# A change to a kernel

A Trainium2 kernel in raw Bass. Each change is traced through the code before it is run; then its result is given, and at the end why.

## The inputs

The reference program's inputs, by name, type and shape:

~~~text
x: float32 [1250, 512]
src: int32 [40000]
dst: int32 [40000]
edge_weight1: float32 [40000, 1]
L0_gnn_eps: float32 [4]
L0_gnn_We: float32 [4, 1, 512]
L0_gnn_be: float32 [4, 512]
L0_gnn_W1: float32 [4, 512, 512]
L0_gnn_b1: float32 [4, 512]
L0_gnn_gamma: float32 [4, 512]
L0_gnn_beta: float32 [4, 512]
L0_gnn_W2: float32 [4, 512, 512]
L0_gnn_b2: float32 [4, 512]
~~~

## The kernel

This version passes the check below. Parts that the changes do not touch are left out, as marked.

~~~python
import itertools
import numpy as np
import concourse.bass as bass
from concourse import mybir
from contextlib import ExitStack
def gnn_layers(nc, x_pad, src_t, src_late, dst_t, w_t, We, be, W1, W2, b2, vectors, eps, out):
    fp32 = mybir.dt.float32
    bf16 = mybir.dt.bfloat16
    fp32r = mybir.dt.float32r
    i32 = mybir.dt.int32
    ALU = mybir.AluOpType
    ACT = mybir.ActivationFunctionType
    P = 128
    L, D, _ = W1.shape
    C = D // P
    N = out.shape[0]
    BLOCKS = x_pad.shape[0] // P
# ... lines 18 to 23 left out
    HALF = P // 2
    T = -(-EDGES // P)
    LAST = T - (BLOCKS - 1) * STEP
    assert T_PAD == BLOCKS * STEP and STEP * P == P * EDGES // N
    QUADS = STEP // 4
# ... lines 29 to 35 stand in the diff
    def quads_of(pair, runs, tiles, sizes):
        window = [sum(j >= first for first in runs[1:]) for j in range(tiles)]
        turns = sorted(range(tiles), key=lambda j: (j - runs[window[j]], j))
        ends = np.cumsum(sizes)
        return [[(pair * PAIR + 4 * q + k, pair * PAIR + j, window[j]) for k, j in enumerate(turns[end - size:end])]
                for q, (size, end) in enumerate(zip(sizes, ends))]
# ... lines 42 to 46 left out
    SHORT_RUNS = [-(-SHORT * g // WINDOWS) for g in range(WINDOWS)]
# ... lines 48 to 64 left out
    PE_TILES = [[(i, q) for i in range(BLOCKS) for q in pe_quads(l, i)] for l in range(L)]
    BY_TILE = sorted((STEPS[i][q][-1][1], i % 2, i, q) for i, q in PE_TILES[-1])
    COLUMNS = {(i, q): k for k, (_, _, i, q) in enumerate(BY_TILE)}
    assert all(place in COLUMNS for tiles in PE_TILES for place in tiles)
# ... lines 69 to 74 left out
    EARLY_COLUMNS, GROUP_COLUMNS = {}, []
    for _, slots in EARLY:
        first = len(COLUMNS) + len(EARLY_COLUMNS)
        for slot in sorted(slots):
            EARLY_COLUMNS[slot] = len(COLUMNS) + len(EARLY_COLUMNS)
        GROUP_COLUMNS.append((first, first + len(slots)))
# ... lines 81 to 114 left out
    with ctx:
        def sb(name, shape, dt=fp32):
            return ctx.enter_context(nc.sbuf_tensor(name, shape, dt))
        def sem(name):
            return ctx.enter_context(nc.semaphore(name))
# ... lines 120 to 130 left out
        W1_sb = sb("W1_sb", [P, C, D])
        W2_sb = rows[:, W2_SLOT:W2_SLOT + C, :]
        b2_bc = sb("b2_bc", [P, D])
        be_bc = sb("be_bc", [P, D])
        We_bc = sb("We_bc", [P, D])
        pair_sb = sb("pair_sb", [P, 2, D])
        carry = sb("carry", [P, D])
        u = sb("u", [P, D])
        uT = sb("uT", [P, C, P])
# ... lines 140 to 166 left out
        ident = sb("ident", [P, P])
        place = sb("place", [P, 3, P + PLACED])
# ... lines 169 to 178 left out
        vec = sb("vec", [P, 3, C])
# ... lines 180 to 182 left out
        mv = sb("mv", [P, C, 2])
        eps_col = sb("eps_col", [P, 1])
        std = sb("std", [P, C])
# ... lines 186 to 192 stand in the diff
        ln_std = sb("ln_std", [P, BLOCKS])
        ln_rstd = sb("ln_rstd", [P, BLOCKS])
        src_one = sb("src_one", [P, 1], i32)
# ... lines 196 to 200 left out
        We_ps = pb("We_ps", [P, D])
        pair_ps = [pb(f"pair_ps{h}", [P, D]) for h in range(2)]
        uT_ps = pb("uT_ps", [P, C, P])
        h_ps = pb("h_ps", [P, C, P])
        y_ps = [pb(f"y_ps{b}", [P, D]) for b in range(3)]
        cols_ps = y_ps[2][:, P:2 * P]
        node_ps = y_ps[2][:, 2 * P:2 * P + BLOCKS]
        base_ps = h_ps[:, :, :].rearrange("p c n -> p (c n)")[:, 0:T_PAD]
        be_ps = uT_ps[:, :, :].rearrange("p c n -> p (c n)")
        w_ps = h_ps[:, 0, 0:6]
        w_sum_ps = h_ps[:, 0, 8:11]
        def place0(i, n=PLACED):
            return place[:, i % 3, 0:n]
        def place1(i, a, z):
            return place[:, i % 3, P + a:P + z]
# ... lines 216 to 235 left out
        w_sum_ready = sem("w_sum_ready")
# ... lines 237 to 262 left out
        vectors_loaded = sem("vectors_loaded")
        W1_loaded = sem("W1_loaded")
# ... lines 265 to 267 left out
        quad_summed = [sem(f"quad_summed{q}") for q in range(QUADS)]
        onehot_ready = sem("onehot_ready")
        pair_copied = [sem(f"pair_copied{h}") for h in range(2)]
        carry_copied = sem("carry_copied")
        eps_ready = sem("eps_ready")
# ... lines 273 to 278 stand in the diff
        h_part_summed = sem("h_part_summed")
        h_part_copied = sem("h_part_copied")
        stats_done = sem("stats_done")
        var_ready = sem("var_ready")
        std_ready = sem("std_ready")
# ... lines 284 to 289 stand in the diff
        y_added = sem("y_added")
        x_updated = sem("x_updated")
        half_summed = sem("half_summed")
# ... lines 293 to 305 left out
        slow_cleared = sem("slow_cleared")
        slow_u = sem("slow_u")
        def y_stage(b):
            return rows[:, b, :]
        def table_stage(b):
            return rows[:, STEP // 2 + b, :]
        def last_h(c):
            return [h_ps[:, 0, :], pair_ps[0][:, 0:P], pair_ps[1][:, 0:P], uT_ps[:, 0, :]][c]
        SLOW_SUMS = 8
        def real_rows(b):
            lo = MARGIN if b == 0 else 0
            hi = TAIL if b == BLOCKS - 1 else P
# ... lines 318 to 325 left out
        VECTORS, ADDED = 16 * 2, 16 * 2
# ... lines 327 to 329 left out
        spread_banks = [y_ps[0], y_ps[1], pair_ps[0]]
# ... lines 331 to 333 left out
        HALVES = [slice(0, D // 2), slice(D // 2, D)]
        def y_half(h):
            return y_ps[(BLOCKS - 1 + h) % 3][:, HALVES[h]]
        GROUPS = [slice(0, 1), slice(1, 2), slice(2, C)]
        LAG = 4
        AHEAD = 3
        HR_ORDER = [(m, c) for g in GROUPS for m in range(AHEAD) for c in range(C)[g]]
        HR_ORDER += [(m, c) for m in range(AHEAD, BLOCKS) for c in range(C)]
        def hi_part(k):
            b = ORDER[k]
            nc.scalar.copy(table_parts[:, 0, b, :], table_stage(b)).then_inc(hi_ready, 1)
        def lo_part(engine, ops, k, n, ready):
            b = ORDER[k]
            engine.wait_ge(hi_ready, n + k + 1)
            ops.tensor_tensor(table_parts[:, 1, b, :], table_stage(b), table_parts[:, 0, b, :],
                              ALU.subtract).then_inc(ready, 1)
# ... lines 350 to 352 left out
        def _(sp):
# ... lines 354 to 356 left out
            sp.dma_start(be_bc[:, :], be[0:1, :].to_broadcast([P, D])).then_inc(be_loaded, 16)
            sp.dma_start(We_bc[:, :], We[0:1, :].to_broadcast([P, D])).then_inc(We_loaded, 16)
# ... lines 359 to 362 left out
            def write_block(k, part=slice(0, D)):
# ... lines 364 to 366 left out
            def load_vectors(l):
                sp.dma_start(eps_cur[:, :], eps[l:l + 1, :].to_broadcast([P, 1])).then_inc(vectors_loaded, 16)
                sp.dma_start(vec[:, :, :], vectors[l:l + 1, :, :, :].rearrange("o p v c -> p (o v) c")).then_inc(vectors_loaded, 16)
            def load_W1(l):
                sp.dma_start(W1_sb[:, :, :], W1[l:l + 1, :, :].rearrange("o (c p) d -> p (o c) d", p=P)).then_inc(W1_loaded, 16)
# ... lines 372 to 375 left out
            for l in range(L):
# ... lines 377 to 381 left out
                sp.wait_ge(quad_summed[7], BLOCKS * l + 3)
                sp.dma_start(b2_bc[:, :], b2[l:l + 1, :].to_broadcast([P, D])).then_inc(added_loaded, 16)
                sp.dma_start(be_bc[:, :], be[l + 1:l + 2, :].to_broadcast([P, D])).then_inc(added_loaded, 16)
                sp.wait_ge(quad_summed[7], BLOCKS * (l + 1))
                for c in range(C):
                    if c:
                        sp.wait_ge(quad_summed[c - 1], BLOCKS * (l + 1) + 1)
                    sp.dma_start(W2_sb[:, c, :], W2[l, c * P:(c + 1) * P, :]).then_inc(W2_loaded, 16)
                sp.wait_ge(bn_ready, len(GROUPS) * (l + 1))
# ... lines 391 to 398 left out
                else:
                    sp.dma_start(We_bc[:, :], We[l + 1:l + 2, :].to_broadcast([P, D])).then_inc(We_loaded, 16)
# ... lines 401 to 414 left out
        def _(pool):
# ... lines 416 to 442 left out
            def gather_early(l):
                pool.wait_ge(zero_written, 16)
                pool.wait_ge(early_src_ready, 1)
                for q in EARLY_QUADS:
                    pool.wait_ge(quad_summed[q], BLOCKS * l + 1)
# ... lines 448 to 459 left out
            with pool.If(slow == 0):
                for l in range(L):
# ... lines 462 to 464 left out
                    for i in range(BLOCKS):
                        for q in range(QUADS):
# ... lines 467 to 470 left out
                            pool.wait_ge(quad_summed[q], BLOCKS * l + i + 1)
# ... lines 472 to 485 left out
        def _(act):
            def keep_consts():
                nc.scalar.copy(cols_ps, cols[:, 0:P])
                nc.scalar.copy(node_ps, node[:, :]).then_inc(consts_ready, 1)
# ... lines 490 to 494 left out
            nc.scalar.copy(We_ps[:, :], We_bc[:, :]).then_inc(We_ready, 1)
            act.wait_ge(src_turned, 1)
            nc.scalar.copy(src_rows, y_ps[1][0:ALL_COLUMNS, 0:P]).then_inc(src_rows_ready, 1)
            def keep_spread(m):
                act.wait_ge(src_spread, m + 1)
                k, z = SPREAD[m]
                to = src_bc[:, k:z, :] if k < len(COLUMNS) else early_bc(k - len(COLUMNS), z - len(COLUMNS))
# ... lines 502 to 508 left out
            def next_w(b):
                act.wait_ge(w_copied, 2 * b)
                nc.scalar.copy(pair_w[:, 2, :], pair_w[:, 1, :]).then_inc(w_shifted, 1)
# ... lines 512 to 522 left out
            def scale_u(n, i):
                act.wait_ge(block_summed, n + 1)
                nc.scalar.activation(u[:, :], x_now[:, i, :], ACT.Identity, scale=eps1[:, 0:1]).then_inc(u_scaled, 1)
            def slow_scale_u(n, i):
                act.wait_ge(block_summed, n + 1)
                nc.scalar.copy(w_sum_cur[:, :], w_sum[:, bass.ds(i, 1)])
                nc.scalar.activation(u[:, :], x_now[:, bass.ds(i, 1), :].rearrange("p o d -> p (o d)"),
                                     ACT.Identity, scale=eps1[:, 0:1]).then_inc(u_scaled, 1)
            def copy_pair(h, n, summed, value):
                act.wait_ge(block_summed, n + 1)
                act.wait_ge(summed, value)
                nc.scalar.copy(pair_sb[:, h, :], pair_ps[h][:, :]).then_inc(pair_copied[h], 1)
            def finish_block(n):
                act.wait_ge(block_summed, n + 2)
                act.wait_ge(h_summed, n + 1)
                nc.scalar.copy(uT[:, :, :], uT_ps[:, :, :]).then_inc(uT_copied, 1)
            def finish_h(n, i):
                act.wait_ge(h_summed, n + 2)
                at = P * i + GUARD - MARGIN
                for c in range(C):
                    last = nc.scalar.activation(hT[:, c, at:at + P], h_ps[:, c, :], ACT.Identity,
                                                bias=vec[:, 0, c:c + 1])
                last.then_inc(h_copied, 1)
            def slow_finish_h(n, i):
                act.wait_ge(h_summed, n + 2)
                for c in range(C):
                    last = nc.scalar.activation(
                        hT[:, c:c + 1, bass.ds(P * i + GUARD - MARGIN, P)].rearrange("p o n -> p (o n)"),
                        h_ps[:, c, :], ACT.Identity, bias=vec[:, 0, c:c + 1])
                last.then_inc(h_copied, 1)
            act.wait_ge(flag_ready, 1)
            slow = act.value_load(flag[0:1, 0:1], min_val=0, max_val=1)
            def layer_begins(l):
                act.wait_ge(vectors_loaded, VECTORS * (l + 1))
                nc.scalar.activation(eps1[:, :], eps_cur[:, :], ACT.Identity, bias=1.0).then_inc(eps_ready, 1)
                act.wait_ge(eps_ready, l + 1)
            def edges(l):
                for i in range(BLOCKS):
                    n = BLOCKS * l + i
                    if 0 < i:
                        copy_pair(1, n - 1, quad_summed[7], n + 1)
# ... lines 564 to 568 left out
                    if 0 < i:
                        finish_block(n - 1)
                        nc.scalar.copy(carry[:, :], pair_sb[:, 1, :]).then_inc(carry_copied, 1)
                    scale_u(n, i)
# ... lines 573 to 580 stand in the diff
                act.wait_ge(src_loaded, 16)
                act.wait_ge(negw_ready, 1)
                with act.Fori(0, T) as t:
                    act.wait_ge(slow_done, T * l + t + 1)
                    nc.scalar.copy(src_one[:, :], src_all[:, bass.ds(t, 1)])
                    nc.scalar.copy(row_one[:, :], row_all[:, bass.ds(t, 1)])
                    nc.scalar.copy(negw_one[:, :], negw_all[:, bass.ds(t, 1)]).then_inc(slow_cols, 1)
                with act.Fori(0, BLOCKS) as i:
                    n = BLOCKS * l + i
                    slow_scale_u(n, i)
                    finish_block(n)
                    slow_finish_h(n, i)
            def dense(l):
                def std_of(g):
                    f = GROUPS[g]
                    act.wait_ge(var_ready, C * l + f.stop)
                    nc.scalar.activation(std[:, f], mv[:, f, 1], ACT.Sqrt, bias=eps_col[:, 0:1]).then_inc(std_ready, 1)
                def bn_relu(b, c):
                    at = GUARD - MARGIN + P * b
                    nc.scalar.activation(hT[:, c, at:at + P], hT[:, c, at:at + P], ACT.Relu,
                                         bias=bn_bias[:, c:c + 1], scale=bn_scale[:, c:c + 1]).then_inc(hr_ready, 1)
                def bn_relus(m):
                    for k, (place, c) in enumerate(HR_ORDER):
                        if place == m or m == 0 and place < AHEAD:
                            if k == 0:
# ... lines 606 to 611 stand in the diff
                            bn_relu(ORDER[place], c)
                def prepare_layer():
                    act.wait_ge(We_loaded, 16 * (l + 2))
                    nc.scalar.copy(We_ps[:, :], We_bc[:, :]).then_inc(We_ready, 1)
# ... lines 616 to 659 left out
        def _(dve):
# ... lines 661 to 673 left out
            nc.vector.tensor_scalar(src_padded[:, :], src_all[:, 0:STEP], float(MARGIN), None,
                                    ALU.add).then_inc(src_padded_ready, 1)
            dve.wait_ge(dst_loaded, 16)
            then_wait(nc.vector.tensor_scalar(row_all[:, :], dst_all[:, :], float(MARGIN), None, ALU.add))
            dve.sem_inc(row_ready, 1)
            dve.wait_ge(iotas, 1)
            then_wait(nc.vector.tensor_tensor(rest[:, :], row_all[:, :], starts[:, :], ALU.subtract))
            then_wait(nc.vector.tensor_scalar(local_all[:, :], rest[:, :], 0.0, None, ALU.is_lt))
            then_wait(nc.vector.scalar_tensor_tensor(rest[:, :], rest[:, :], float(PLACED - 1), local_all[:, :],
# ... lines 683 to 685 left out
            def window_begins(a, z, run):
                first = base_ps[:, a:z].rearrange("p (r k) -> p r k", k=run)[:, :, 0:1]
# ... lines 688 to 696 left out
            then_wait(nc.vector.scalar_tensor_tensor(rest[:, :], local_all[:, :], 0.0, rest[:, :], ALU.is_lt, ALU.add))
            nc.vector.scalar_tensor_tensor(rest[:, :], local_all[:, :], float(WIN - 1), rest[:, :],
                                           ALU.is_gt, ALU.add, accum_out=bad[:, :]).then_inc(bad_counted, 1)
# ... lines 700 to 718 left out
            def add_early(l, e):
# ... lines 720 to 722 left out
                nc.vector.tensor_tensor(rows[:, slot, :], early_bank(e), rows[:, slot, :],
                                        ALU.add).then_inc(early_added, 1)
            def make_early_src():
                first = len(COLUMNS)
# ... lines 727 to 732 left out
                nc.vector.scalar_tensor_tensor(early_rest[:, :], src_cols[:, first:], float(P * (BLOCKS - 1) - MARGIN),
                                               early_rest[:, :], ALU.is_lt, ALU.mult).then_inc(early_chain, 1)
# ... lines 735 to 752 left out
            then_wait(nc.vector.tensor_scalar(ok[:, :], pair_ps[1][:, 0:1], 0.0, None, ALU.is_equal))
# ... lines 754 to 760 left out
            for g, at in enumerate(windows):
                nc.vector.tensor_scalar(target[at, 0:2 * BLOCKS - 1], base_ps[at, RUNS[g]:whole:PAIR],
                                        place_in[at, 0:1], None, ALU.add)
                first = whole + SHORT_RUNS[g]
# ... lines 765 to 767 left out
            then_wait(nc.vector.tensor_tensor(target[:, :], target[:, :], starts[:, 0:T_PAD:PAIR], ALU.subtract))
# ... lines 769 to 778 left out
            then_wait(nc.vector.tensor_scalar(negw_all[:, :], w_all[:, :], -1.0, None, ALU.mult))
            dve.sem_inc(negw_ready, 1)
            dve.wait_ge(be_loaded, 16)
            for k, b in enumerate(ORDER):
                dve.wait_ge(x_loaded[b // 2], 16)
                nc.vector.tensor_tensor(table_stage(b), x_now[:, b, :], be_bc[:, :], ALU.add).then_inc(staged, 1)
# ... lines 785 to 791 left out
            def split_w(b):
                left = negw_all[:, STEP * b:STEP * (b + 1)]
                for k in range(3):
                    then_wait(nc.vector.tensor_copy(w_parts_cur[:, :, k], left))
                    if k < 2:
                        then_wait(nc.vector.tensor_tensor(w_rest[:, :], left, w_parts_cur[:, :, k], ALU.subtract))
                        left = w_rest[:, :]
            def messages(q, l, i):
                dve.wait_ge(landed[q], landed_count(q, l, i))
                if l == 0 and i == 0 and q in FROM_X:
                    for slot, tile, _ in STEPS[i][q]:
                        if tile not in ON_PE[l][i]:
                            last = nc.vector.tensor_tensor(rows[:, slot, :], be_ps, rows[:, slot, :], ALU.add)
                    last.then_inc(be_added, 1)
                    dve.wait_ge(be_added, FROM_X.index(q) + 1)
                for slot, tile, _ in STEPS[i][q]:
                    t = STEP * i + tile
                    We_of, row = We_ps[:, :], rows[:, slot, :]
                    if tile in ON_PE[l][i]:
                        k = PE_TILES[l].index((i, q))
                        dve.wait_ge(tile_gathered, PE_DONE[l] + k + 1)
                        We_of, row = We_bc[:, :], y_ps[k % 2][:, :]
                    last = nc.vector.scalar_tensor_tensor(rows[:, slot, :], We_of, negw_all[:, t:t + 1], row,
                                                          ALU.mult, ALU.max)
                last.then_inc(v_ready[q], 1)
            def finish_u(n, weight, ready):
                dve.wait_ge(u_scaled, n + 1)
                return nc.vector.scalar_tensor_tensor(u[:, :], We_ps[:, :], weight, u[:, :],
                                                      ALU.mult, ALU.add).then_inc(ready, 1)
            def block_stats(n, i):
                dve.wait_ge(h_copied, n + 1)
# ... lines 823 to 829 left out
                return last
            def mean_and_variance(l, c):
# ... lines 832 to 848 stand in the diff
                return last
            def edge_step(l, i):
                n = BLOCKS * l + i
                for h in range(2):
                    dve.wait_ge(quad_summed[4 * h + 3], n + 1)
                    tiles = SHORT if i == BLOCKS - 1 and h == 1 else PAIR
                    make_onehot(onehot[:, h, 0:tiles, :], STEP * i + h * PAIR, tiles).then_inc(onehot_ready, 1)
                    for q in range(4 * h, 4 * h + 4):
# ... lines 857 to 872 left out
                        if l and i == 0 and q == 1:
                            for e in range(8, 12):
                                add_early(l, e)
                            make_src_onehot(l, 0)
# ... lines 877 to 882 stand in the diff
                                make_src_onehot(l, k)
                        if q == 0 and l == 0 and i == 0:
# ... lines 885 to 891 left out
                        if q == (3 if i < BLOCKS - 1 else 2) and l == 0:
                            keep_w(i).then_inc(w_sum_ready, 1)
                            dve.wait_ge(w_sum_ready, i + 1)
                        if i > 2 and q == (4 if i < BLOCKS - 1 else 7):
                            dve.wait_ge(h_copied, n)
# ... lines 897 to 901 left out
                        if q == 6 and i < BLOCKS - 1:
                            dve.wait_ge(block_summed, n + 1)
                            make_place(i + 1)
# ... lines 905 to 911 stand in the diff
            def layer_begins(l):
                dve.wait_ge(x_updated, BLOCKS * l + 1)
                dve.wait_ge(We_ready, l + 1)
                dve.wait_ge(consts_ready, l + 1)
            def edges(l):
# ... lines 917 to 920 left out
                dve.wait_ge(vectors_loaded, VECTORS * (l + 1))
                for c in range(C):
                    if c < C - 1:
                        dve.wait_ge(h_part_summed, (C - 1) * l + c + 1)
                    else:
                        dve.wait_ge(h_summed, BLOCKS * l + BLOCKS + 1)
                    nc.vector.tensor_scalar(
                        hT[:, c, GUARD - MARGIN + (BLOCKS - 1) * P:GUARD - MARGIN + BLOCKS * P], last_h(c),
                        vec[:, 0, c:c + 1], None, ALU.add).then_inc(h_part_copied if c < C - 1 else h_copied, 1)
                    if c < C - 1:
                        dve.wait_ge(h_part_copied, (C - 1) * l + c + 1)
                    else:
                        dve.wait_ge(h_copied, BLOCKS * l + BLOCKS + 1)
                    nc.vector.bn_stats(stats[:, c, BLOCKS + 1, :],
                                       hT[:, c, GUARD - MARGIN + (BLOCKS - 1) * P:GUARD + N]).then_inc(stats_done, 1)
                    for g, f in enumerate(GROUPS[:-1]):
# ... lines 937 to 939 left out
                bn_scales(l, len(GROUPS) - 1)
            def slow_edges(l):
# ... lines 942 to 948 left out
                for q in (0, 1, 2, 7):
                    dve.sem_inc(quad_summed[q], BLOCKS)
# ... lines 951 to 954 left out
                with dve.Fori(0, T) as t:
                    k0 = (2 + BLOCKS) * (T * l + t)
                    dve.wait_ge(slow_landed, 16 * (T * l + t + 1))
                    nc.vector.scalar_tensor_tensor(rows[:, 0, :], We_ps[:, :], negw_one[:, 0:1], rows[:, 0, :],
                                                   ALU.mult, ALU.max).then_inc(slow_chain, 1)
                    dve.wait_ge(slow_chain, k0 + 1)
                    nc.vector.scalar_tensor_tensor(rows[:, 1, :], We_ps[:, :], negw_one[:, 0:1], rows[:, 0, :],
                                                   ALU.mult, ALU.subtract).then_inc(slow_chain, 1)
                    for b in range(BLOCKS):
                        m = BLOCKS * (T * l + t) + b
                        dve.wait_ge(slow_chain, k0 + 2 + b)
                        nc.vector.tensor_scalar(onehot_block, cols[:, 0:P], float(P * b), row_one[:, 0:1],
                                                ALU.add, ALU.is_equal).then_inc(slow_onehot, 1)
                        dve.wait_ge(slow_summed, m + 1)
                        nc.vector.tensor_tensor(sums[:, b, :], sums[:, b, :], y_ps[0][:, :],
                                                ALU.subtract).then_inc(slow_chain, 1)
                    dve.wait_ge(slow_chain, k0 + 2 + BLOCKS)
                    dve.sem_inc(slow_done, 1)
                with dve.Fori(0, BLOCKS) as i:
                    n = BLOCKS * l + i
                    finish_u(n, w_sum_cur[:, 0:1], slow_u)
                    dve.wait_ge(slow_u, n + 1)
                    nc.vector.tensor_tensor(
# ... lines 978 to 983 stand in the diff
                for c in range(C):
                    mean_and_variance(l, c)
                for g in range(len(GROUPS)):
                    bn_scales(l, g)
            def dense(l):
                dve.wait_ge(added_loaded, ADDED * (l + 1))
                def add_b2(k, b):
                    dve.wait_ge(y_summed, BLOCKS * l + k + 1)
                    nc.vector.tensor_tensor(y_stage(b), y_ps[k % 3][:, :], b2_bc[:, :], ALU.add).then_inc(y_added, 1)
                    dve.wait_ge(y_added, BLOCKS * l + k + 1)
                def add_b2_half(b, h):
                    summed, added = (half_summed, half_added) if h == 0 else (y_summed, y_added)
                    count = l + 1 if h == 0 else BLOCKS * (l + 1)
                    dve.wait_ge(summed, count)
                    nc.vector.tensor_tensor(y_stage(b)[:, HALVES[h]], y_half(h), b2_bc[:, HALVES[h]],
                                            ALU.add).then_inc(added, 1)
                    dve.wait_ge(added, count)
                if l == L - 1:
                    def ln_second(k, b):
# ... lines 1003 to 1005 left out
                        nc.vector.tensor_scalar(y_stage(b), table_stage(b), ln_mv[:, b, 0:1], ln_rstd[:, b:b + 1],
                                                ALU.subtract, ALU.mult).then_inc(ln_ready, 1)
                    for k, b in enumerate(ORDER):
# ... lines 1009 to 1014 left out
                        nc.vector.scalar_tensor_tensor(table_stage(b), y_stage(b), 0.0, x_now[:, b, :],
                                                       ALU.max, ALU.add).then_inc(ln_chain, 1)
# ... lines 1017 to 1023 left out
                else:
                    for k, b in enumerate(ORDER):
                        if k < BLOCKS - 1:
                            add_b2(k, b)
                            nc.vector.scalar_tensor_tensor(table_stage(b), y_stage(b), 0.0, be_bc[:, :],
                                                           ALU.max, ALU.add).then_inc(staged, 1)
                        else:
                            for h, f in enumerate(HALVES):
                                add_b2_half(b, h)
                                nc.vector.scalar_tensor_tensor(
                                    table_stage(b)[:, f], y_stage(b)[:, f], 0.0, be_bc[:, f],
                                    ALU.max, ALU.add).then_inc(staged if h else half_staged, 1)
# ... lines 1036 to 1053 left out
        def _(pe):
# ... lines 1055 to 1057 left out
            nc.tensor.matmul(pair_ps[1][:, 0:1], ones[:, :], bad[:, :], start=True, stop=True).then_inc(bad_summed, 1)
# ... lines 1059 to 1062 left out
            def spread_src(m):
                if m >= 3:
                    pe.wait_ge(src_bc_ready, m - 2)
                for k in range(*SPREAD[m]):
                    at = (k - SPREAD[m][0]) * P
                    last = nc.tensor.matmul(spread_banks[m % 3][:, at:at + P],
                                            ident[0:ALL_COLUMNS, k:k + 1].to_broadcast([ALL_COLUMNS, P]), src_rows,
# ... lines 1070 to 1073 left out
            def sum_w(b):
                if b:
                    pe.wait_ge(w_sum_ready, b)
                    pe.wait_ge(w_copied, 2 * b)
                    pe.wait_ge(h_copied, b)
# ... lines 1079 to 1088 left out
            def place_w(b):
                pe.wait_ge(w_copied, 2 * b + 2)
                pe.wait_ge(place_ready, b + 1)
                nc.tensor.matmul(w_sum_ps, place0(b, P), pair_w[:, 0, :], start=True, stop=False, skip_group_check=True)
                if b:
                    nc.tensor.matmul(w_sum_ps[0:PLACED - HALF, :], place1(b - 1, HALF, PLACED), pair_w[:, 2, :],
                                     start=False, stop=False, skip_group_check=True)
                nc.tensor.matmul(w_sum_ps[HALF:P, :], place1(b, 0, HALF), pair_w[:, 1, :],
                                 start=False, stop=True, skip_group_check=True).then_inc(w_placed, 1)
            def sum_quad(q, l, i):
# ... lines 1099 to 1101 left out
                for t in quad:
                    slot, tile, win = t
                    last = nc.tensor.matmul(pair_ps[h][WIN * win:WIN * (win + 1), :],
                                            onehot[:, h, tile - h * PAIR, :], rows[:, slot, :],
                                            start=t in firsts, stop=t in lasts)
                last.then_inc(quad_summed[q], 1)
            def edge_step(l, i):
                n = BLOCKS * l + i
                final = i == BLOCKS - 1
                for q in range(QUADS):
                    if q % 4 == 0:
                        pe.wait_ge(pair_copied[q // 4], n + 1)
# ... lines 1114 to 1116 left out
                        make_early_rows(l, 8 + 2 * q)
                        make_early_rows(l, 9 + 2 * q)
                    if 0 < i:
                        if q == 0:
                            open_block(n - 1, l, i - 1, True)
                            add_first_pair(n - 1, i - 1)
                        if q == (1 if final else 2):
                            close_block(n - 1, i - 1)
                        if q == (2 if final else 3):
                            product_h(n - 1, l, i - 1)
                    gather_share(l, QUADS * i + q)
                    if q == 0 and l == 0 and i == 0:
                        sum_w(0)
                    if q == 1 and l == 0:
                        place_w(i)
                    if q == 3 and final:
                        open_block(n, l, i, True)
                    if q == 4 and final:
                        add_first_pair(n, i)
                    if q == 6 and not final and l == 0:
                        sum_w(i + 1)
            def gather_share(l, place):
                k, products = SHARES[l].get(place, (0, []))
                if not products:
                    return
# ... lines 1142 to 1145 left out
                for part, b in products:
                    last = nc.tensor.matmul(y_ps[k % 2][:, :], src_onehot[:, k % 2, b, :], table_parts[:, part, b, :],
# ... lines 1148 to 1150 left out
            def early_bank(e):
                return [uT_ps[:, :, :].rearrange("p c n -> p (c n)"), h_ps[:, :, :].rearrange("p c n -> p (c n)"),
                        y_ps[0][:, :], y_ps[1][:, :]][e % 4]
# ... lines 1154 to 1169 left out
                last.then_inc(early_gathered, 1)
            def open_block(n, l, i, pairs):
                pe.wait_ge(u_ready, n + 1)
                pe.wait_ge(uT_copied, n + 1)
                chunks = [slice(c * P, (c + 1) * P) for c in range(C)]
                for c, f in enumerate(chunks):
                    last = nc.tensor.matmul(uT_ps[:, c, :], u[:, f], ident[:, :], start=(c == 0),
                                            stop=not pairs, is_transpose=True, skip_group_check=True)
                if not pairs:
                    last.then_inc(block_summed, 1)
                    return
                pe.wait_ge(place_ready, n + 1)
                if not i:
                    return
                pe.wait_ge(carry_copied, (BLOCKS - 1) * l + i + 1)
                for c, f in enumerate(chunks):
                    nc.tensor.matmul(uT_ps[:, c, 0:PLACED - HALF], carry[:, f], place1(i - 1, HALF, PLACED),
                                     start=False, stop=False, skip_group_check=True)
            def add_first_pair(n, i):
                pe.wait_ge(pair_copied[0], n + 2)
                for c in range(C):
                    f = slice(c * P, (c + 1) * P)
                    nc.tensor.matmul(uT_ps[:, c, 0:PLACED], pair_sb[:, 0, f], place0(i),
                                     start=False, stop=False, skip_group_check=True)
            def close_block(n, i):
                pe.wait_ge(pair_copied[1], n + 2)
                for c in range(C):
# ... lines 1197 to 1203 stand in the diff
                if i is not None:
# ... lines 1205 to 1217 stand in the diff
            pe.wait_ge(flag_ready, 1)
            slow = pe.value_load(flag[0:1, 0:1], min_val=0, max_val=1)
            def edges(l):
                if l == 0:
                    pe.wait_ge(src_bc_ready, SPREADS)
                    gather_share(l, -1)
                else:
                    for e in range(8):
                        make_early_rows(l, e)
# ... lines 1227 to 1235 stand in the diff
                        pe.wait_ge(slow_onehot, BLOCKS * (T * l + t) + b + 1)
                        nc.tensor.matmul(y_ps[0][:, :], onehot_block, rows[:, 1, :],
                                         start=True, stop=True).then_inc(slow_summed, 1)
                with pe.Fori(0, BLOCKS) as i:
                    open_block(BLOCKS * l + i, l, i, False)
                    product_h(BLOCKS * l + i, l)
            def dense(l):
                idle_products(y_ps[0][:, :], WARM)
                pe.wait_ge(W2_loaded, 16 * C * (l + 1))
                for k, (m, c) in enumerate(HR_ORDER[:-C]):
                    if m < AHEAD:
                        pe.wait_ge(hr_ready, C * BLOCKS * l + k + 1)
                    elif c == 0:
# ... lines 1249 to 1252 left out
                    last = nc.tensor.matmul(y_ps[m % 3][:, :], hT[:, c, at:at + P], W2_sb[:, c, :],
# ... lines 1254 to 1274 left out
def kernel(**inputs):
    import concourse.bacc as bacc
    from concourse.bass_utils import run_bass_kernel_spmd
    P, STEP, MARGIN = 128, 32, 16
    x = np.asarray(inputs["x"])
    N, D = x.shape
# ... lines 1281 to 1283 left out
    def padded(a, size, fill, before=0):
# ... lines 1285 to 1291 left out
    L = W1.shape[0]
# ... lines 1293 to 1313 left out
~~~

## The check

Each version is built for the chip and then run in the instruction-level simulator with its race detector on. The run must end, and the outputs must be finite and agree with the reference within bounds. A version can fail by a data race, a semaphore race, a deadlock, NaN or inf, wrong values, a read of memory that it has not written, or a refusal by the build. The simulator fills memory that was never written with NaN and refuses most reads of bytes that still belong to an earlier tile.

## Change 1, to the kernel above

~~~diff
--- before.py
+++ after.py
@@ -29,7 +29,7 @@
     EPS = 1e-05
     TAIL = N - (BLOCKS - 1) * P + MARGIN
     WARM = 4
-    GAP = 3
+    GAP = 2
     GUARD = 2 * P
     PLACED = HALF + 2 * MARGIN
     table = nc.dram_tensor("node_table", (N + 1, D), fp32, kind="Internal").ap()
@@ -186,7 +186,8 @@
         unread = sb("unread", [P, 1])
         rstd = sb("rstd", [P, C])
         bn_scale = sb("bn_scale", [P, C])
-        bn_shift = sb("bn_shift", [P, C])
+        minus_scale = sb("minus_scale", [P, C])
+        minus_gamma = sb("minus_gamma", [P, C])
         bn_bias = sb("bn_bias", [P, C])
         ln_stats = sb("ln_stats", [P, BLOCKS, 6])
         ln_mv = sb("ln_mv", [P, BLOCKS, 2])
@@ -273,6 +274,9 @@
         u_scaled = sem("u_scaled")
         u_ready = sem("u_ready")
         block_summed = sem("block_summed")
+        rest_copied = sem("rest_copied")
+        half_block_summed = sem("half_block_summed")
+        half_uT_copied = sem("half_uT_copied")
         uT_copied = sem("uT_copied")
         h_summed = sem("h_summed")
         h_copied = sem("h_copied")
@@ -284,6 +288,8 @@
         ln_var_ready = sem("ln_var_ready")
         ln_std_ready = sem("ln_std_ready")
         bn_chain = sem("bn_chain")
+        minus_gamma_ready = sem("minus_gamma_ready")
+        scale_ready = sem("scale_ready")
         bn_ready = sem("bn_ready")
         hr_ready = sem("hr_ready")
         y_summed = sem("y_summed")
@@ -573,8 +579,12 @@
                     copy_pair(0, n, quad_summed[3], n + 2)
                     if 0 < i:
                         finish_h(n - 1, i - 1)
-                copy_pair(1, n, quad_summed[7], n + 2)
-                finish_block(n)
+                act.wait_ge(block_summed, n + 1)
+                act.wait_ge(quad_summed[7], n + 2)
+                nc.scalar.copy(pair_sb[:, 1, 0:D // 2], pair_ps[1][:, 0:D // 2]).then_inc(pair_copied[1], 1)
+                act.wait_ge(half_block_summed, l + 1)
+                act.wait_ge(h_summed, n + 1)
+                nc.scalar.copy(uT[:, 0:C // 2, :], uT_ps[:, 0:C // 2, :]).then_inc(half_uT_copied, 1)
                 act.wait_ge(h_copied, n + 1)
                 nc.scalar.activation(unread[:, :], eps_col[:, :], ACT.Sqrt)
             def slow_edges(l):
@@ -606,6 +616,7 @@
                                 std_of(0)
                             for g, f in enumerate(GROUPS):
                                 if k == AHEAD * f.start:
+                                    act.wait_ge(scale_ready, len(GROUPS) * l + g + 1)
                                     act.wait_ge(bn_ready, len(GROUPS) * l + g + 1)
                                 if g + 1 < len(GROUPS) and k == AHEAD * f.start + (AHEAD - 1) * (f.stop - f.start):
                                     std_of(g + 1)
@@ -832,17 +843,23 @@
                 dve.wait_ge(stats_done, C * l + c + 1)
                 nc.vector.bn_aggr(mv[:, c, :], stats[:, c, 2:BLOCKS + 2, :].rearrange("p s k -> p (s k)"),
                                   ).then_inc(var_ready, 1)
+            def negate_gamma(l):
+                dve.wait_ge(vectors_loaded, VECTORS * (l + 1))
+                nc.vector.tensor_scalar(minus_gamma[:, :], vec[:, 1, :], -1.0, None, ALU.mult).then_inc(minus_gamma_ready, 1)
             def bn_scales(l, g):
                 f = GROUPS[g]
                 dve.wait_ge(std_ready, len(GROUPS) * l + g + 1)
                 nc.vector.reciprocal(rstd[:, f], std[:, f]).then_inc(bn_chain, 1)
-                dve.wait_ge(bn_chain, 3 * (len(GROUPS) * l + g) + 1)
-                dve.wait_ge(vectors_loaded, VECTORS * (l + 1))
-                nc.vector.tensor_tensor(bn_scale[:, f], rstd[:, f], vec[:, 1, f], ALU.mult).then_inc(bn_chain, 1)
-                dve.wait_ge(bn_chain, 3 * (len(GROUPS) * l + g) + 2)
-                nc.vector.tensor_tensor(bn_shift[:, f], mv[:, f, 0], bn_scale[:, f], ALU.mult).then_inc(bn_chain, 1)
-                dve.wait_ge(bn_chain, 3 * (len(GROUPS) * l + g) + 3)
-                nc.vector.tensor_tensor(bn_bias[:, f], vec[:, 2, f], bn_shift[:, f], ALU.subtract).then_inc(bn_ready, 1)
+                dve.wait_ge(bn_chain, 2 * (len(GROUPS) * l + g) + 1)
+                dve.wait_ge(minus_gamma_ready, l + 1)
+                nc.vector.tensor_tensor(minus_scale[:, f], rstd[:, f], minus_gamma[:, f], ALU.mult).then_inc(bn_chain, 1)
+                nc.vector.tensor_tensor(bn_scale[:, f], rstd[:, f], vec[:, 1, f], ALU.mult).then_inc(scale_ready, 1)
+                dve.wait_ge(bn_chain, 2 * (len(GROUPS) * l + g) + 2)
+                for c in range(C)[f]:
+                    last = nc.vector.scalar_tensor_tensor(bn_bias[:, c:c + 1], mv[:, c:c + 1, 0],
+                                                          minus_scale[:, c:c + 1], vec[:, 2, c:c + 1],
+                                                          ALU.mult, ALU.add)
+                last.then_inc(bn_ready, 1)
             def kept_stats(i):
                 for c in range(C):
                     last = nc.vector.bn_stats(stats[:, c, i, :], hT[:, c, P * i:P * (i + 1)])
@@ -877,6 +894,8 @@
                             make_src_onehot(l, 1)
                         if l == 0 and i == 4 and q == 1:
                             make_early_src()
+                        if i == 4 and q == 3:
+                            negate_gamma(l)
                         if q in pe_quads(l, i):
                             k = PE_TILES[l].index((i, q)) + 2
                             if k < len(PE_TILES[l]):
@@ -905,7 +924,13 @@
                         if q == 7 and i == BLOCKS - 1:
                             dve.wait_ge(h_copied, n + 1)
                             kept_stats(i)
+                            dve.wait_ge(block_summed, n + 1)
+                            dve.wait_ge(carry_copied, (BLOCKS - 1) * l + BLOCKS)
+                            dve.wait_ge(quad_summed[7], n + 2)
+                            nc.vector.tensor_copy(pair_sb[:, 1, D // 2:D], pair_ps[1][:, D // 2:D]).then_inc(rest_copied, 1)
                             late_stats(BLOCKS, GUARD + (BLOCKS - 2) * P, GUARD - MARGIN + (BLOCKS - 1) * P)
+                            dve.wait_ge(block_summed, n + 2)
+                            nc.vector.tensor_copy(uT[:, C // 2:C, :], uT_ps[:, C // 2:C, :]).then_inc(uT_copied, 1)
             dve.wait_ge(cleared, 1)
             dve.wait_ge(flag_ready, 1)
             slow = dve.value_load(flag[0:1, 0:1], min_val=0, max_val=1)
@@ -978,6 +1003,7 @@
                         u[:, :], rows[:, bass.ds(SLOW_SUMS + i, 1), :].rearrange("p o d -> p (o d)"), u[:, :],
                         ALU.add).then_inc(u_ready, 1)
                     block_stats(n, i)
+                negate_gamma(l)
                 dve.wait_ge(h_copied, BLOCKS * l + BLOCKS + 1)
                 late_stats(BLOCKS, GUARD + (BLOCKS - 2) * P, GUARD - MARGIN + (BLOCKS - 1) * P)
                 late_stats(BLOCKS + 1, GUARD - MARGIN + (BLOCKS - 1) * P, GUARD + N).then_inc(stats_done, C)
@@ -1197,7 +1223,27 @@
                     last = nc.tensor.matmul(uT_ps[:, c, HALF:P], pair_sb[:, 1, c * P:(c + 1) * P], place1(i, 0, HALF),
                                             start=False, stop=True, skip_group_check=True)
                 last.then_inc(block_summed, 1)
-            def product_h(n, l, i=None, apart=False):
+            def close_last(n, l, i):
+                for h, copied, count in ((0, pair_copied[1], n + 2), (1, rest_copied, l + 1)):
+                    pe.wait_ge(copied, count)
+                    for c in range(2 * h, 2 * h + 2):
+                        last = nc.tensor.matmul(uT_ps[:, c, HALF:P], pair_sb[:, 1, c * P:(c + 1) * P],
+                                                place1(i, 0, HALF), start=False, stop=True, skip_group_check=True)
+                    last.then_inc(block_summed if h else half_block_summed, 1)
+            def product_last(n, l, i):
+                pe.wait_ge(half_uT_copied, l + 1)
+                pe.wait_ge(W1_loaded, 16 * (l + 1))
+                pe.wait_ge(h_copied, n + 1)
+                pe.wait_ge(w_sum_ready, min(i + 2, BLOCKS))
+                for c, first, end in ((0, 0, 2), (1, 0, 2), (0, 2, C), (1, 2, C), (2, 0, C), (3, 0, C)):
+                    if (c, first) == (0, 2):
+                        pe.wait_ge(uT_copied, n + 2)
+                    for k in range(first, end):
+                        last = nc.tensor.matmul(last_h(c), W1_sb[:, k, c * P:(c + 1) * P], uT[:, k, :],
+                                                start=(k == 0), stop=(k == C - 1), skip_group_check=True)
+                    if end == C:
+                        last.then_inc(h_summed if c == C - 1 else h_part_summed, 1)
+            def product_h(n, l, i=None):
                 pe.wait_ge(W1_loaded, 16 * (l + 1))
                 pe.wait_ge(uT_copied, n + 2)
                 pe.wait_ge(h_copied, n + 1)
@@ -1205,13 +1251,9 @@
                     pe.wait_ge(w_sum_ready, min(i + 2, BLOCKS))
                 for c in range(C):
                     for k in range(C):
-                        last = nc.tensor.matmul(last_h(c) if apart else h_ps[:, c, :],
-                                                W1_sb[:, k, c * P:(c + 1) * P], uT[:, k, :],
+                        last = nc.tensor.matmul(h_ps[:, c, :], W1_sb[:, k, c * P:(c + 1) * P], uT[:, k, :],
                                                 start=(k == 0), stop=(k == C - 1))
-                    if c == C - 1:
-                        last.then_inc(h_summed, 1)
-                    elif apart:
-                        last.then_inc(h_part_summed, 1)
+                last.then_inc(h_summed, 1)
             def idle_products(to, times):
                 for _ in range(times):
                     nc.tensor.matmul(to, src_onehot[:, 0, 0, :], table_parts[:, 0, 0, :], start=True, stop=True)
@@ -1227,9 +1269,8 @@
                 for i in range(BLOCKS):
                     edge_step(l, i)
                 idle_products(y_ps[0][:, :], GAP)
-                close_block(BLOCKS * l + i, i)
-                idle_products(y_ps[0][:, :], GAP)
-                product_h(BLOCKS * l + i, l, i, apart=True)
+                close_last(BLOCKS * l + i, l, i)
+                product_last(BLOCKS * l + i, l, i)
             def slow_edges(l):
                 with pe.Fori(0, T) as t:
                     for b in range(BLOCKS):
~~~

### Trace

1. The hunks, in order.
 - `GAP` goes from 3 to 2: fewer idle products on `y_ps[0]`.
 - `bn_shift` goes. `minus_scale` and `minus_gamma`, [P, C], come in.
 - New semaphores: `rest_copied`, `half_block_summed`, `half_uT_copied`, `minus_gamma_ready`, `scale_ready`.
 - ACT, end of `edges`: it copies half of `pair_ps[1]` and half of `uT_ps`.
 - ACT, `bn_relus`: an extra wait on `scale_ready`.
 - DVE, `negate_gamma` and `bn_scales`: new arithmetic, and `bn_chain` counts 2 per group.
 - DVE, `edge_step`: `negate_gamma` at i = 4, q = 3. At the last q = 7 it copies the other halves of `pair_ps[1]` and `uT_ps`.
 - DVE, `slow_edges`: `negate_gamma(l)`.
 - PE: `close_last` and `product_last` replace the last `close_block` and the `apart` form of `product_h`. One idle burst goes.

2. Does the batch-norm algebra hold? Before, bias = beta − mean·(rstd·gamma). Now `minus_scale` = rstd·(−gamma), and the scalar form gives mean·`minus_scale` + beta, the same value. `mv[:, c:c + 1, 0]`, the pointer scalar and `vec[:, 2, c:c + 1]` are all [P, 1] in SBUF. The operands are legal and start at partition 0.

3. Are the `bn_chain` counts right? For l = 0, g = 0 the reciprocal makes 1 and `minus_scale` makes 2, against waits for 1 and 2. For g = 2 the base is 4, with waits for 5 and 6. For l = 1, g = 0 the base is 6. `scale_ready` gets one increment per group, matching ACT's wait for 3·l + g + 1. `bn_scale` reads `rstd` after the `bn_chain` wait, and `vec` after `minus_gamma_ready`, which follows `vectors_loaded`. For g = 2, `last.then_inc(bn_ready, 1)` stands on c = 3 while c = 2 has no increment. The ACT and DVE queues are strict FIFO by the Trainium skill's PSUM page, and the two writes touch separate columns.

4. Is `minus_gamma` written once per layer before use? In the fast path it is written at i = 4, q = 3, ahead of the final `bn_scales`. In the slow path `negate_gamma(l)` precedes the `bn_scales` loop. Each path adds exactly one to `minus_gamma_ready`. ACT waits for the same vectors at the start of its layer, so the new DVE wait asks for nothing late.

5. Can the end of the edge phase deadlock? Take the last block, n = BLOCKS·l + BLOCKS − 1.
 - ACT waits `block_summed` n + 1 (the previous block) and `quad_summed[7]` n + 2, then increments `pair_copied[1]`.
 - DVE waits `block_summed` n + 1, `carry_copied` (BLOCKS − 1)·l + BLOCKS, and `quad_summed[7]` n + 2, then increments `rest_copied`. The carry target is what `open_block` already asks for at i = BLOCKS − 1.
 - PE takes `pair_copied[1]`, runs c = 0, 1 and increments `half_block_summed`. It takes `rest_copied`, runs c = 2, 3 and increments `block_summed` to n + 2.
 - ACT then gives `half_uT_copied`; DVE, after `late_stats`, gives `uT_copied`. No cycle appears. The call to `messages(7)` is in lines left out, so its exact place is not checked.

6. Does `uT_copied`, now incremented by two engines, race? ACT's increment for block n − 1 was consumed by PE's `product_h(n - 1)` at n + 1. PE reaches `close_last` afterwards, and DVE's increment follows `block_summed` n + 2. The next ACT increment waits for the next layer's block, whose `open_block` waits for DVE's. The increments are chained.

7. SBUF hazards of the DVE halves. `pair_sb[:, 1, D // 2:D]` was last read by PE's previous close and by ACT's carry copy, and DVE waits for both. `uT[:, C // 2:C, :]` was last read by `product_h(n - 1)`. DVE waits `h_copied` n + 1, which follows `h_summed` n + 1, and later `block_summed` n + 2. ACT writes the disjoint halves. These accesses are ordered.

8. Does `product_last` compute the right sums? Its order is c0 k0–1, c1 k0–1, c0 k2–3, c1 k2–3, c2 all, c3 all. The targets are `h_ps`, `pair_ps[0]`, `pair_ps[1]` and `uT_ps`, four banks, so an open group in one bank is untouched by a start in another. c3 overwrites `uT_ps` only after `half_uT_copied` and `uT_copied`. `h_part_summed` rises after c0, c1 and c2, and `h_summed` after c3, as the DVE loop expects. The values are right.

9. Which accesses meet inside one PSUM bank? `uT_ps` is [P, C, P] in fp32 with C = 4: 4·128·4 = 2048 bytes, exactly one bank. PE's h = 0 pass ends with an increment of `half_block_summed`. ACT answers with `nc.scalar.copy(uT[:, 0:C // 2, :], uT_ps[:, 0:C // 2, :])`, reading all four quadrants of the bank. PE's next wait is only `pe.wait_ge(copied, count)` with `rest_copied` ≥ l + 1. It then writes `uT_ps[:, c, HALF:P]` for c = 2, 3, into the same bank over all 128 partitions.

10. Does anything order ACT's read against that write? `rest_copied` comes from DVE after `quad_summed[7]` and knows nothing of `half_uT_copied`. PE waits for `half_uT_copied` only later, in `product_last`. ACT's other wait, `h_summed` n + 1, concerns the previous block. With `rest_copied` already at l + 1, PE issues c = 2, 3 straight behind c = 1 while ACT begins its copy. The columns are disjoint, 0–255 against 256–511, so the bytes do not overlap and the values stay right. The bank and quadrants do overlap. The Trainium skill's PSUM page says that a TensorE write and a ScalarE read in one bank and quadrant collide even on disjoint columns, and that guarding goes by bank and quadrant.

11. Are there more pairs of this kind? ACT reads `pair_ps[1][:, 0:D // 2]` and DVE reads `pair_ps[1][:, D // 2:D]` after the same `quad_summed[7]` count, with no order between them, in one bank. DVE's read of `uT_ps[:, C // 2:C, :]` and ACT's read of the lower half are unordered as well. The same page counts read against read by two engines as a collision. The older code spreads `last_h` over four banks and `y_half` over two, so its part-by-part reads stay clear of the bank PE writes next; the new halves do not.

12. Weighing. The arithmetic, counts, SBUF order and progress all close. What remains is the unordered bank sharing. PE's write of `uT_ps` chunks 2–3 against ACT's read of chunks 0–1 is the strongest case, with the two-engine reads of `pair_ps[1]` earlier in time. The values would be correct, so the forecast is a reported PSUM bank conflict. The main doubt is whether the detector works by bank or only by overlapping bytes.

Verdict before the run: it fails with a data race (chance of passing: 42 in 100).

### Result

The version failed with a data race.

~~~text
PsumBankConflict: PSUM bank conflict (core 0): Activation READ(pair_ps1) and the earlier DVE READ(pair_ps1) both use PSUM bank 2, partitions 0-31, and nothing orders them: the earlier instruction is DVE instruction #606 and engine Activation is only synchronized with DVE instructions through #597.
Prior Instruction I-6945 : DVE TensorCopy wait:S[quad_summed7]>=11 out=[dt.float32@pair_sb_set+768:[[1024, 128], [1, 256]]] in=[dt.float32@pair_ps1_set+256:[[512, 128], [1, 256]]]  update:S[rest_copied]++1
Current Instruction I-4419 : ACT TensorCopy wait:S[quad_summed7]>=11 out=[dt.float32@pair_sb_set+512:[[1024, 128], [1, 256]]] in=[dt.float32@pair_ps1_set:[[512, 128], [1, 256]]]  update:S[pair_copied1]++1
~~~

## Trying a fix

Step 11 found this: I-6945, DVE's `pair_ps1` read, and I-4419, Activation's, both wait only for `quad_summed7` 11; Activation's knowledge stops at #597, short of #606. The repair tried here orders these reads and also step 10's `uT_ps` read before PE's second-half write.

~~~diff
--- before.py
+++ after.py
@@ -928,4 +928,5 @@
                             dve.wait_ge(carry_copied, (BLOCKS - 1) * l + BLOCKS)
                             dve.wait_ge(quad_summed[7], n + 2)
+                            dve.wait_ge(pair_copied[1], n + 2)
                             nc.vector.tensor_copy(pair_sb[:, 1, D // 2:D], pair_ps[1][:, D // 2:D]).then_inc(rest_copied, 1)
                             late_stats(BLOCKS, GUARD + (BLOCKS - 2) * P, GUARD - MARGIN + (BLOCKS - 1) * P)
@@ -1226,4 +1227,6 @@
             def close_last(n, l, i):
                 for h, copied, count in ((0, pair_copied[1], n + 2), (1, rest_copied, l + 1)):
+                    if h:
+                        pe.wait_ge(half_uT_copied, l + 1)
                     pe.wait_ge(copied, count)
                     for c in range(2 * h, 2 * h + 2):
~~~

DVE's `pair_ps[1]` read now follows Activation's. PE's second `uT_ps` half follows Activation's read, and DVE's `uT_ps` read follows PE through `block_summed`, so both banks are ordered. Activation's copies need neither `rest_copied` nor the second half, so no cycle appears. The next layer's `pair_copied[1]` increment stays behind DVE's wait. The remaining risk is a left-out access or a fault that the first message hid; a pass is likely. Chance of passing: 85 in 100.

The patched version passed the check.

The run confirms that the two waits together pass the check; it was not run on a chip. They cure the fault. The `uT_ps` wait was not tested alone. The try's "both wait only for `quad_summed7` 11" holds only for the waits that the message prints on the two instructions: in the code both engines wait for `block_summed` first, and DVE for `carry_copied` too, and none of these orders the two reads. Three overlaps go: the `pair_ps[1]` half copies, PE's second half beside ACT's `uT_ps` copy, and DVE's `uT_ps` copy beside ACT's.

## Why change 1 failed

By the Trainium skill's PSUM page, two engines on one bank and quadrant must be ordered, even for two reads of disjoint columns. Before the change one ACT copy, `copy_pair(1, n, quad_summed[7], n + 2)`, read all of `pair_ps[1]`, and `finish_block(n)` read `uT_ps` only after PE had closed all its chunks.

On a chip, by that page, overlapping reads bring an error status and mostly wrong data.

The trace in hindsight. Step 11 decided it. Step 12 put `uT_ps`, PE write against ACT read, in front as "the strongest case", while noting that the other pair comes earlier in time; the message names that earlier pair. Step 10's "the values stay right" and step 12's "The values would be correct" do not hold on a chip, where colliding reads mostly return wrong data even from disjoint columns.

The result settles step 12's doubt: the checker works by bank and partitions, and it counts read against read. The `uT_ps` overlaps of steps 9 to 11 follow from the code but were named by no message; the patched version orders them with one wait in `close_last`. Step 5 left the place of `messages` open because those lines are left out.

To carry over. When a change splits a PSUM copy between ACT and DVE, or lets PE finish one half while another engine reads the other, check that the accesses lie in different banks or different 32-partition quadrants, or that a semaphore orders them; disjoint columns do not help, and two reads count.
